# A change to a kernel

A Trainium2 kernel in raw Bass. Each change is traced through the code before it is run; then its result is given, and at the end why.

## The inputs

From the reference program:

~~~python
kernel_name = 'mk_macaron_d1_jaxref_r8_de7a00'
~~~

The reference program's inputs, by name, type and shape:

~~~text
L0_attn_x: float32 [8, 256, 128]
L0_attn_w_q: float32 [128, 128]
L0_attn_w_k: float32 [128, 128]
L0_attn_w_v: float32 [128, 128]
L0_attn_w_o: float32 [128, 128]
L0_ffn_Wg: float32 [128, 8]
L0_ffn_bg: float32 [8]
L0_ffn_W1: float32 [8, 128, 512]
L0_ffn_b1: float32 [8, 512]
L0_ffn_W2: float32 [8, 512, 128]
L0_ffn_b2: float32 [8, 128]
L0_ffn_gamma: float32 [128]
L0_ffn_beta: float32 [128]
~~~

## The kernel

This version passes the check below. Parts that the changes do not touch are left out, as marked.

~~~python
from contextlib import ExitStack
import concourse.bass as bass
import numpy as np
from concourse import mybir
F32 = mybir.dt.float32
F32R = mybir.dt.float32r
U32 = mybir.dt.uint32
ALU = mybir.AluOpType
ACT = mybir.ActivationFunctionType
AX = mybir.AxisListType
P = 128
BATCH, SEQ, D = 8, 256, 128
HEADS, HD = 16, 8
EXPERTS, HID = 8, 512
LN_EPS = 1e-5
TOKENS = BATCH * SEQ
TILES = TOKENS // P
GROUP = 512
GROUPS = TOKENS // GROUP
GT = GROUP // P
CH = HID // P
STEPS = GROUPS * EXPERTS
BT = SEQ // P
HG = 4
SLOT = P // HG
TU = 16
SU = 8
SCALE = HD ** -0.5
SMALL = 9
M0, M1 = 6, 7
class Steps:
    def __init__(self, base):
        self.base, self.n = base, 0
    def up(self):
        self.n += 1
        return 1
    def now(self):
        return self.base + self.n
GATE_STEPS = 8
CLOCK_UNITS = (0, 2, 4, 9, 10, 12)
START_SCORES, START_SCORES_T = 1, 1
def build(nc, x, w1, w2, wg, bg, b1, b2, gamma, beta, watt, rope, sel, ones_at, eye, iota8, out):
    with ExitStack() as ctx:
        def sb(name, shape, dt=F32):
            return ctx.enter_context(nc.sbuf_tensor(name, shape, dt))
        def sem(name):
            return ctx.enter_context(nc.semaphore(name))
        ps = ctx.enter_context(nc.psum_tensor("ps", [P, 8, 512], F32))
        gate_rows = nc.dram_tensor("gate_rows", [2 * GROUPS, EXPERTS, GROUP], F32, kind="Internal").ap()
# ... lines 50 to 91 left out
        acc = sb("acc", [P, GROUP])
# ... lines 93 to 123 left out
        def norm_sems(kind):
            return sem(f"{kind}_stats"), sem(f"{kind}_var_ready"), sem(f"{kind}_rstd_ready")
# ... lines 126 to 131 left out
        gt_filled, gt_copied, gt_stored, base_filled = (
            sem("gt_filled"), sem("gt_copied"), sem("gt_stored"), sem("base_filled"))
        gate_b_loaded = [sem(f"gate_b_loaded{e}") for e in range(EXPERTS)]
        tail_filled, beta_added, x_done = sem("tail_filled"), sem("beta_added"), sem("x_done")
        up_filled, gelu_done, lo_done = sem("up_filled"), sem("gelu_done"), sem("lo_done")
        down_filled, scaled, acc_done = sem("down_filled"), sem("scaled"), sem("acc_done")
# ... lines 138 to 151 left out
        def tiles(g, n=GT):
            return bass.ds(g * n, n)
        @block.sync
        def _(sp):
            def store_gates(n):
                sp.wait_ge(gt_copied, n + 1)
                sp.dma_start(gate_rows[bass.ds(n, 1), :, :].rearrange("a e n -> (a e) n"),
                             gates_t[:, :]).then_inc(gt_stored, 16)
                sp.wait_ge(gt_stored, 16 * n + 16)
            def load_gates(n, e):
                sp.dma_start(gate_b[:, e, :],
                             gate_rows[bass.ds(n, 1), e, :].broadcast_to([P, GROUP])).then_inc(gate_b_loaded[e], 16)
            def store_x(g):
                sp.wait_ge(x_done, GROUPS + g + 1)
                sp.dma_start(out[tiles(g), :, :].rearrange("t p d -> p t d"),
                             x_tok[:, tiles(g), :]).then_inc(stored, 16)
            def next_gates(phase, g):
                n = phase * GROUPS + g
                store_gates(n + 1)
                for e in range(EXPERTS):
                    sp.wait_ge(scaled, n * EXPERTS + e + 1)
                    load_gates(n + 1, e)
            sp.dma_start(x_tok[:, 0:GT, :], x[0:GT, :, :].rearrange("t p d -> p t d")).then_inc(x_loaded[0], 16)
            sp.dma_start(ident[:, :], eye).then_inc(eye_loaded, 16)
            for e in range(EXPERTS):
# ... lines 177 to 182 left out
                if e == 0:
                    for dst, src in ((wg_sb[:, :], wg), (bg_sb[:, :], bg), (b1_sb[:, :, :], b1), (b2_sb[:, :], b2),
                                     (gam[:, :], gamma), (bet[:, :], beta), (iota_sb[:, :], iota8),
                                     (rope_sb[:, :, :], rope), (shift_row[:, :], ones_at)):
                        sp.dma_start(dst, src).then_inc(small_loaded, 16)
            for phase in range(2):
                store_gates(phase * GROUPS)
                for e in range(EXPERTS):
                    if phase and e == 3:
                        sp.wait_ge(att_done, BATCH + 1)
                    load_gates(phase * GROUPS, e)
                if phase == 0:
                    next_gates(0, 0)
                    sp.wait_ge(w_split, EXPERTS)
# ... lines 197 to 209 left out
        def _(gp):
            def rstd_of(norm, i, n):
                _, var_ready, rstd_ready = norm
                gp.wait_ge(var_ready, i + 1)
                gp.tensor_tensor(rstd[:, 0:n], mv[:, 0:n, 1], eps[:, 0:n], ALU.add).then_inc(rstd_ready, 1)
                gp.wait_ge(rstd_ready, 2 * i + 1)
                gp.tensor_tensor(rstd[:, 0:n], rstd[:, 0:n], neg_half[:, 0:n], ALU.pow).then_inc(rstd_ready, 1)
            def gate_exp(n):
                gp.wait_ge(gap_ready, n + 1)
                gp.tensor_tensor(e2[:, :], euler[:, :], gap[:, :], ALU.pow).then_inc(e2_ready, 1)
            def split_low(e):
                gp.wait_ge(w_hi_done, e + 1)
                gp.tensor_tensor(w_lo[:, :, e, :], w_raw[:, :, e, :], w_hi[:, :, e, :].bitcast(F32),
                                 ALU.subtract).then_inc(w_split, 1)
            def add_beta(n, g):
                gp.wait_ge(ln_done, n + 1)
                gp.tensor_tensor(x_tok[:, tiles(g), :], x_tok[:, tiles(g), :],
                                 bet[:, :].unsqueeze(1).broadcast_to([P, GT, D]), ALU.add).then_inc(beta_added, 1)
            def low_rotated(b, p):
                gp.wait_ge(rot_hi_done, b + 1)
                gp.tensor_tensor(rot_lo[:, p, :, :], rot, rot_hi[:, p, :, :].bitcast(F32),
                                 ALU.subtract).then_inc(rot_ready, 1)
            def body(phase, g, first=False, last=False):
                n = phase * GROUPS + g
                for e in range(EXPERTS):
                    if e:
                        gp.wait_ge(scaled, n * EXPERTS + e + 1)
                        gp.wait_ge(acc_done, n * EXPERTS + e)
                        gp.tensor_tensor(acc[:, :], acc[:, :], tmp[:, e % 2, :], ALU.add).then_inc(acc_done, 1)
                    if first and e + 4 < EXPERTS:
                        split_low(e + 4)
                    if e == 0 and not (isinstance(g, int) and g == 0):
                        rstd_of(post_norm, n - 1, GT)
                    if e == 1 and not last:
                        rstd_of(pre_norm, n + 1, GT)
                    if e == 3:
                        add_beta(n, g)
                    if e == 5 and not last:
                        gate_exp(n + 1)
                    if last and phase == 0:
                        if e in (1, 3):
                            rstd_of(att_norm, e // 2, BT)
                        if e == 6:
                            low_rotated(0, 0)
                        if e == 7:
                            low_rotated(1, 1)
                if last:
                    rstd_of(post_norm, n, GT)
            def batch(b, p, norm, more):
                if more:
                    low_rotated(b + 2, p)
                if norm:
                    rstd_of(att_norm, b + 3, BT)
            gp.memset(neg_half[:, :], -0.5).then_inc(consts_set, 1)
            gp.memset(euler[:, :], float(np.exp(1.0))).then_inc(consts_set, 1)
            gp.memset(eps[:, :], LN_EPS).then_inc(consts_set, 1)
            gp.wait_ge(consts_set, 3)
            rstd_of(pre_norm, 0, GT)
            gp.wait_ge(small_loaded, 16 * SMALL)
            gp.tensor_scalar(bet[:, :], bet[:, :], 0.5, None, ALU.mult).then_inc(halved, 1)
            gp.tensor_scalar(gam[:, :], gam[:, :], 0.5, None, ALU.mult).then_inc(halved, 1)
            gp.wait_ge(halved, 2)
            split_low(0)
            gate_exp(0)
            split_low(1)
            split_low(2)
            split_low(3)
            body(0, 0, first=True)
            with gp.Fori(1, GROUPS - 1) as g:
                body(0, g)
            body(0, GROUPS - 1, last=True)
            rstd_of(att_norm, 2, BT)
            gp.wait_ge(lo_done, GROUPS * EXPERTS * CH)
            gp.memset(ring_g[:, :], 1.0).then_inc(ones_set, 1)
            gp.wait_ge(down_filled, GROUPS * EXPERTS)
            gp.memset(shift.bitcast(F32), 0.0).then_inc(shift_zeroed, 1)
            batch(0, 0, True, True)
            with gp.Fori(0, 2) as i:
                batch(2 * i + 1, 1, True, True)
                batch(2 * i + 2, 0, True, True)
            batch(5, 1, False, True)
            rstd_of(pre_norm, GROUPS, GT)
            gate_exp(GROUPS)
            body(1, 0)
            with gp.Fori(1, GROUPS - 1) as g:
                body(1, g)
            body(1, GROUPS - 1, last=True)
        @block.tensor
        def _(pe):
            def pass3(out_ap, wh, wl, vh, vl, start=True, stop=True):
                pe.matmul(out_ap, wh, vh, start=start, stop=False)
                pe.matmul(out_ap, wh, vl, start=False, stop=False)
                return pe.matmul(out_ap, wl, vh, start=False, stop=stop)
            def transpose_x(n, bank=M0):
                pe.wait_ge(ln_done, n + 1)
                for t in range(GT):
                    mm = pe.transpose(ps[:, bank, t * P:(t + 1) * P], xn[:, t, :], ident[:, :])
                mm.then_inc(xt_filled, 1)
            def router(n, bank=M1):
                pe.wait_ge(xt_copied, n + 1)
                for t in range(GT):
                    mm = pe.matmul(ps[:, bank, t * EXPERTS:(t + 1) * EXPERTS], x_t[:, t * P:(t + 1) * P],
                                   wg_sb[:, :], start=True, stop=True)
                mm.then_inc(logits_filled, 1)
            def transpose_gates(n, bank=M1):
                pe.wait_ge(gates_ready, n + 1)
                for t in range(GT):
                    mm = pe.transpose(ps[0:EXPERTS, bank, t * P:(t + 1) * P], gates[:, t, :], ident[:, :])
                mm.then_inc(gt_filled, 1)
            def base(n, g):
                pe.wait_ge(gt_copied, n + 1)
                cols = bass.ds(g * GROUP, GROUP)
                pe.matmul(ps[:, M0, :], b2_sb[:, :], gates_t[:, :], start=True, stop=False)
                pe.matmul(ps[:, M0, :], ident_r[:, :], x_hi[:, cols], start=False, stop=False)
                pe.matmul(ps[:, M0, :], ident_r[:, :], x_lo[:, cols], start=False, stop=True).then_inc(base_filled, 1)
            def up(n, g, e, split=False):
                if split:
                    pe.wait_ge(w_split, e + 1)
                if e == 0:
                    pe.wait_ge(xlo_done, n + 1)
                s = n * EXPERTS + e
                cols = bass.ds(g * GROUP, GROUP)
                for c in range(CH):
                    if not (isinstance(s, int) and s == 0):
                        pe.wait_ge(gelu_done, (s - 1) * CH + c + 1)
                    w = slice(c * P, (c + 1) * P)
                    pass3(ps[:, c, :], w_hi[:, 0, e, w], w_lo[:, 0, e, w], x_hi[:, cols], x_lo[:, cols])\
                        .then_inc(up_filled, 1)
            def down(n, e):
                s = n * EXPERTS + e
                if not (isinstance(s, int) and s < 2):
                    pe.wait_ge(scaled, s - 1)
                for c in range(CH):
                    pe.wait_ge(lo_done, s * CH + c + 1)
                    w = slice(c * P, (c + 1) * P)
                    mm = pass3(ps[:, 4 + e % 2, :], w_hi[:, 1, e, w], w_lo[:, 1, e, w],
                               g_hi[:, e % 2, c, :], g_lo[:, e % 2, c, :], c == 0, c == CH - 1)
                mm.then_inc(down_filled, 1)
            def transpose_out(n, bank=M1):
                pe.wait_ge(acc_done, EXPERTS * (n + 1))
                for t in range(GT):
                    mm = pe.transpose(ps[:, bank, t * P:(t + 1) * P], acc[:, t * P:(t + 1) * P], ident[:, :])
                mm.then_inc(tail_filled, 1)
            def a_transpose_x(b):
                pe.wait_ge(a_ln_done, b + 1)
                for t in range(BT):
                    mm = pe.transpose(ps[:, M1, t * P:(t + 1) * P], xn[:, t, :], ident[:, :])
                mm.then_inc(a_xt_filled, 1)
            def project(p, first_w):
                for m in range(2):
                    mm = pass3(ps[:, M0, m * SEQ:(m + 1) * SEQ], wa_hi[:, first_w + m, :], wa_lo[:, first_w + m, :],
                               ax_hi[:, p, :], ax_lo[:, p, :])
                return mm
            def qk(b, p):
                pe.wait_ge(a_xlo_done, b + 1)
                project(p, 0).then_inc(qk_filled, 1)
            def qk_swapped(b, p):
                pe.wait_ge(cos_done, b + 1)
                project(p, 2).then_inc(qks_filled, 1)
            def values(b, p):
                for t in range(BT):
                    rows = slice(t * P, (t + 1) * P)
                    mm = pass3(ps[:, M0, rows], ax_hi[:, p, rows], ax_lo[:, p, rows], wa_hi[:, 4, :], wa_lo[:, 4, :])
                mm.then_inc(v_filled, 1)
            def start_attention(e):
                if e == 3:
                    a_transpose_x(0)
                if e == 5:
                    pe.wait_ge(att_split, 3)
                    qk(0, 0)
                    a_transpose_x(1)
                if e == 6:
                    qk_swapped(0, 0)
                if e == 7:
                    pe.wait_ge(sin_done, 1)
                    qk(1, 1)
            def body(phase, g, first=False, last=False):
                n = phase * GROUPS + g
                for e in range(EXPERTS):
                    down(n, e)
                    if e + 2 < EXPERTS:
                        up(n, g, e + 2, first)
                    elif not last:
                        up(n + 1, g + 1, e + 2 - EXPERTS)
                    if not last:
                        if e == 3:
                            transpose_x(n + 1)
                        if e == 4:
                            router(n + 1)
                        if e == 6:
                            transpose_gates(n + 1)
                        if e == 7:
                            base(n + 1, g + 1)
                    elif phase == 0:
                        start_attention(e)
                if phase or not last:
                    transpose_out(n)
            def first_head():
                transpose_x(0)
                pe.wait_ge(small_loaded, 16 * SMALL)
                router(0)
                up(0, 0, 0, True)
                transpose_gates(0)
                base(0, 0)
                up(0, 0, 1, True)
            def second_head():
                pe.wait_ge(gt_copied, GROUPS + 1)
                up(GROUPS, 0, 0)
                base(GROUPS, 0)
                up(GROUPS, 0, 1)
            def place(b, p, g):
                if g == 0:
                    pe.wait_ge(rot_ready, b + 1)
                for m in range(2):
                    o = ps[:, M1 - g % 2, m * SEQ:(m + 1) * SEQ]
                    pe.matmul(o, sel_r[:, 2 * m, g, :], rot_hi[:, p, m, :], start=True, stop=False)
                    mm = pe.matmul(o, sel_r[:, 2 * m + 1, g, :], rot_lo[:, p, m, :], start=False, stop=True)
                mm.then_inc(sel_filled, 1)
            def keep_clock(bank, times):
                for _ in range(times):
                    pe.matmul(ps[:, bank, :], ident_r[:, :], sel_r[:, 0, :, :], start=True, stop=True)
            def scores(b, p, *us):
                for u in us:
                    pair, t, jp = u // 4, u // 2 % 2, u % 2
                    pe.wait_ge(max_done, SU * b + u + 1)
                    if u % 4 == 0:
                        pe.wait_ge(qk4_ready, 4 * b + 2 * pair + 2)
                    if isinstance(b, int) and b == 0:
                        keep_clock(2 * (u % 2), START_SCORES)
                    for gg in range(2):
                        for jj in range(2):
                            r = slice(SLOT * (2 * jp + jj), SLOT * (2 * jp + jj + 1))
                            mm = pe.matmul(ps[:, 2 * (u % 2) + jj, gg * SEQ:(gg + 1) * SEQ],
                                           qk4[r, p, 2 * pair + gg, 0, t * P:(t + 1) * P],
                                           qk4[r, p, 2 * pair + gg, 1, :], start=True, stop=True)
                    mm.then_inc(s_filled, 1)
            def place_shifted(b, p, pair):
                pe.wait_ge(shift_ready, 2 * b + pair + 1)
                for gg in range(2):
                    g = 2 * pair + gg
                    at = gg * SEQ
                    pe.matmul(ps[:, M1 - pair, at:at + SEQ], sel_r[:, 0, g, :], rot_hi[:, p, 0, :],
                              start=True, stop=False, skip_group_check=True)
                    pe.matmul(ps[:, M1 - pair, at:at + SEQ], sel_r[:, 1, g, :], rot_lo[:, p, 0, :],
                              start=False, stop=False, skip_group_check=True)
                    for t in range(BT):
                        mm = pe.matmul(ps[:, M1 - pair, at + t * P:at + (t + 1) * P],
                                       shift[:, t * 512 + g * P:t * 512 + (g + 1) * P], ident_r[:, :],
                                       start=False, stop=(t == BT - 1), skip_group_check=True)
                mm.then_inc(qs_filled, 1)
            def scores_t(b, p, *us):
                for u in us:
                    pair, t, j = u // 8, u // 4 % 2, u % 4
                    pe.wait_ge(exp_done, TU * b + u + 1)
                    if u % 8 == 0:
                        pe.wait_ge(qs_ready, 2 * b + pair + 1)
                    first = isinstance(b, int) and b == 0
                    keep_clock(4 + u % 2, START_SCORES_T if first else int(u in CLOCK_UNITS))
                    r = slice(SLOT * j, SLOT * (j + 1))
                    for gg in range(2):
                        g = 2 * pair + gg
                        mm = pe.matmul(ps[:, 4 + u % 2, gg * SEQ:(gg + 1) * SEQ],
                                       qk4[r, p, g, 1, t * P:(t + 1) * P], qs4[r, g, :], start=True, stop=True)
                    mm.then_inc(t_filled, 1)
            def weigh(b, p, pair, *parts):
                if 0 in parts:
                    pe.wait_ge(exp_done, TU * b + 8 * pair + 8 + 2)
                for part in parts:
                    gg, t = part // 2, part % 2
                    for j in range(4):
                        h = 4 * (2 * pair + gg) + j
                        mm = pe.matmul(ps[SLOT * j:SLOT * (j + 1), M0 + pair, gg * SEQ:(gg + 1) * SEQ],
                                       v4[:, p, t, h, :], prob[:, 8 * pair + 4 * t + j, gg * SEQ:(gg + 1) * SEQ],
                                       start=(t == 0), stop=(t == BT - 1))
                if 3 in parts:
                    mm.then_inc(pv_filled, 1)
            def turn_y(b, t):
                pe.wait_ge(y4_ready, 2 * b + 2)
                for g in range(HG):
                    mm = pe.transpose(ps[:, M1 - t, g * P:(g + 1) * P], y4[:, g, t * P:(t + 1) * P], ident[:, :])
                mm.then_inc(yq_filled, 1)
            def transpose_y(b):
                pe.wait_ge(y_ready, 2 * b + 2)
                for t in range(BT):
                    mm = pe.transpose(ps[:, M1, t * P:(t + 1) * P], y_tok[:, t, :], ident[:, :])
                mm.then_inc(yt_filled, 1)
            def project_out(b):
                pe.wait_ge(yt_ready, b + 1)
                for t in range(BT):
                    rows = slice(t * P, (t + 1) * P)
                    mm = pass3(ps[:, M1, rows], yt_hi[:, rows], yt_lo[:, rows], wa_hi[:, 5, :], wa_lo[:, 5, :])
                mm.then_inc(o_filled, 1)
            def batch(b, p, tail=True, place_next=True, project_next=True):
                q, last = 1 - p, not place_next
                if place_next:
                    if tail:
                        pe.wait_ge(att_done, b)
                    pe.wait_ge(qs_ready, 2 * b + 1)
                    place(b + 1, q, 0)
                if tail:
                    pe.wait_ge(y4_ready, 2 * b - 1)
                else:
                    pe.wait_ge(v_ready, 1)
                if place_next:
                    place(b + 1, q, 1)
                scores_t(b, p, 0, 1)
                if place_next:
                    scores(b + 1, q, 0)
                    place(b + 1, q, 2)
                place_shifted(b, p, 1)
                scores_t(b, p, 2)
                if place_next:
                    scores(b + 1, q, 1)
                    pe.wait_ge(qs_ready, 2 * b + 2)
                    place(b + 1, q, 3)
                scores_t(b, p, 3)
                if place_next:
                    pe.wait_ge(qk4_ready, 4 * b + 7)
                else:
                    pe.wait_ge(att_done, b)
                if project_next:
                    a_transpose_x(b + 2)
                scores_t(b, p, 4)
                if place_next:
                    scores(b + 1, q, 2)
                    pe.wait_ge(qk4_ready, 4 * b + 8)
                scores_t(b, p, 5)
                if project_next:
                    qk(b + 2, p)
                if tail:
                    weigh(b - 1, q, 1, 0)
                scores_t(b, p, 6)
                if tail:
                    weigh(b - 1, q, 1, 1)
                if place_next:
                    scores(b + 1, q, 3)
                scores_t(b, p, 7)
                if project_next:
                    qk_swapped(b + 2, p)
                if tail:
                    weigh(b - 1, q, 1, 2)
                if place_next:
                    scores(b + 1, q, 4)
                if tail:
                    weigh(b - 1, q, 1, 3)
                scores_t(b, p, 8)
# ... lines 556 to 641 left out
        def _(act):
            def copy_x(n, g, bank=M0):
                act.wait_ge(xt_filled, n + 1)
                act.activation(x_t[:, :], ps[:, bank, :], ACT.Copy)
                act.activation(x_hi[:, bass.ds(g * GROUP, GROUP)], ps[:, bank, :], ACT.Copy).then_inc(xt_copied, 1)
            def copy_gates(n, bank=M1):
                act.wait_ge(gt_filled, n + 1)
                if not (isinstance(n, int) and n == 0):
                    act.wait_ge(gt_stored, 16 * n)
                act.activation(gates_t[:, :], ps[0:EXPERTS, bank, :], ACT.Copy).then_inc(gt_copied, 1)
            def gelu(n, e):
                s = n * EXPERTS + e
                if not (isinstance(s, int) and s < 2):
                    act.wait_ge(down_filled, s - 1)
                for c in range(CH):
                    act.wait_ge(up_filled, s * CH + c + 1)
                    act.activation(g_hi[:, e % 2, c, :], ps[:, c, :], ACT.Gelu, bias=b1_sb[:, e, c:c + 1])
                    if not (isinstance(s, int) and s == 0):
                        act.wait_ge(lo_done, (s - 1) * CH + c + 1)
                    act.activation(g_full[:, c, :], ps[:, c, :], ACT.Gelu, bias=b1_sb[:, e, c:c + 1])\
                        .then_inc(gelu_done, 1)
            def a_copy_x(b, p):
                act.wait_ge(a_xt_filled, b + 1)
                act.activation(ax_hi[:, p, :], ps[:, M1, 0:SEQ], ACT.Copy).then_inc(a_xhi_done, 1)
            def body(phase, g, last=False):
                n = phase * GROUPS + g
                for e in range(EXPERTS):
                    if e + 2 < EXPERTS:
                        gelu(n, e + 2)
                    elif not last:
                        gelu(n + 1, e + 2 - EXPERTS)
                    if not last:
                        if e == 3:
                            copy_x(n + 1, g + 1)
                        if e == 6:
                            copy_gates(n + 1)
                    elif phase == 0 and e in (3, 5):
                        a_copy_x(e // 2 - 1, e // 2 - 1)
            def copy_values(b, p):
                act.wait_ge(v_filled, b + 1)
                act.activation(v4[:, p, :, :, 0:HD],
                               ps[:, M0, 0:SEQ].rearrange("p (t h c) -> p t h c", t=BT, h=HEADS),
                               ACT.Copy).then_inc(v_ready, 1)
            def copy_placed(b, p, g):
                act.wait_ge(sel_filled, 4 * b + g + 1)
                act.activation(qk4[:, p, g, :, :], ps[:, M1 - g % 2, :].rearrange("p (m n) -> p m n", m=2),
                               ACT.Identity, bias=shift_row[:, :]).then_inc(qk4_ready, 1)
            def copy_shifted(b, pair):
                act.wait_ge(qs_filled, 2 * b + pair + 1)
                act.activation(qs4[:, 2 * pair:2 * pair + 2, :],
                               ps[:, M1 - pair, :].rearrange("p (g n) -> p g n", g=2), ACT.Copy).then_inc(qs_ready, 1)
            def exps(b, *us):
                for u in us:
                    act.wait_ge(t_filled, TU * b + u + 1)
                    act.activation(prob[:, u, :], ps[:, 4 + u % 2, :], ACT.Exp, scale=SCALE).then_inc(exp_done, 1)
            def copy_weighed(b, pair):
                act.wait_ge(pv_filled, 2 * b + pair + 1)
                act.activation(y4[:, 2 * pair:2 * pair + 2, :],
                               ps[:, M0 + pair, :].rearrange("p (g n) -> p g n", g=2), ACT.Copy).then_inc(y4_ready, 1)
            def copy_y(b):
                act.wait_ge(yt_filled, b + 1)
                act.activation(yt_hi, ps[:, M1, 0:SEQ], ACT.Copy).then_inc(ythi_done, 1)
            def batch(b, p, tail=True, place_next=True, project_next=True):
                q, last = 1 - p, not place_next
                if place_next:
                    copy_placed(b + 1, q, 0)
                    copy_placed(b + 1, q, 1)
                exps(b, 0, 1)
                if place_next:
                    copy_placed(b + 1, q, 2)
                copy_shifted(b, 1)
                exps(b, 2)
                if place_next:
                    copy_placed(b + 1, q, 3)
                exps(b, 3)
                if project_next:
                    a_copy_x(b + 2, p)
                exps(b, 4, 5, 6, 7)
                if tail:
                    copy_weighed(b - 1, 1)
                exps(b, 8)
                if last:
                    copy_x(GROUPS, 0, 2)
                exps(b, 9)
                if place_next:
                    copy_values(b + 1, q)
                exps(b, 10)
                if place_next:
                    copy_shifted(b + 1, 0)
                exps(b, 11)
                if tail:
                    copy_y(b - 1)
                exps(b, 12, 13)
                copy_weighed(b, 0)
                exps(b, 14, 15)
                if last:
                    copy_gates(GROUPS, 3)
            def attention():
                copy_placed(0, 0, 0)
                copy_placed(0, 0, 1)
                copy_placed(0, 0, 2)
                copy_placed(0, 0, 3)
                act.wait_ge(ones_set, 1)
                copy_values(0, 0)
                copy_shifted(0, 0)
                batch(0, 0, tail=False)
                with act.Fori(0, 2) as i:
                    batch(2 * i + 1, 1)
                    batch(2 * i + 2, 0)
                batch(5, 1)
                batch(6, 0, project_next=False)
                batch(7, 1, place_next=False, project_next=False)
                copy_weighed(BATCH - 1, 1)
                copy_y(BATCH - 1)
            act.wait_ge(consts_set, 3)
            act.activation(rden[:, 0:GT], neg_half, ACT.Gelu)
            act.wait_ge(small_loaded, 16 * SMALL)
            copy_x(0, 0)
            gelu(0, 0)
            copy_gates(0)
            gelu(0, 1)
            with act.Fori(0, GROUPS - 1) as g:
                body(0, g)
            body(0, GROUPS - 1, last=True)
            act.sem_inc(exp_done, 2)
            act.wait_ge(att_split, 3)
            attention()
            gelu(GROUPS, 0)
            gelu(GROUPS, 1)
            body(1, 0)
            with act.Fori(1, GROUPS - 1) as g:
                body(1, g)
            body(1, GROUPS - 1, last=True)
        @block.vector
        def _(vec):
            def norm_stats(src, count, norm, i):
                stats_done, var_ready, _ = norm
                for t in range(count):
                    vec.bn_stats(stats[:, t, :], src(t)).then_inc(stats_done, 1)
                vec.wait_ge(stats_done, (i + 1) * count)
                vec.memset(pad, 0.0)
                for t in range(count):
                    aggr = vec.bn_aggr(mv[:, t, :], stats[:, t, :])
                aggr.then_inc(var_ready, 1)
            def norm_apply(dst, src, count, norm, i):
                _, var_ready, rstd_ready = norm
                vec.wait_ge(var_ready, i + 1)
                vec.wait_ge(rstd_ready, 2 * i + 2)
                for t in range(count):
                    last = vec.tensor_scalar(dst(t), src(t), mv[:, t, 0:1], rstd[:, t:t + 1],
                                             ALU.subtract, ALU.mult)
                return last
            def x_tile(g, t, n):
                return x_tok[:, bass.ds(g * n + t, 1), :].rearrange("p a d -> p (a d)")
            def norm_in(g, n, stats_part=True, apply_part=True):
                if stats_part:
                    norm_stats(lambda t: x_tile(g, t, GT), GT, pre_norm, n)
                if apply_part:
                    norm_apply(lambda t: xn[:, t, :], lambda t: x_tile(g, t, GT), GT, pre_norm, n)\
                        .then_inc(ln_done, 1)
            def low_x(n, g, bank=M0):
                vec.wait_ge(xt_copied, n + 1)
                cols = bass.ds(g * GROUP, GROUP)
                vec.tensor_tensor(x_lo[:, cols], ps[:, bank, :], x_hi[:, cols].bitcast(F32),
                                  ALU.subtract).then_inc(xlo_done, 1)
            def gating(n, first_part=True, second_part=True, bank=M1):
                iota_b = iota_sb[:, :].unsqueeze(1).broadcast_to([P, GT, EXPERTS])
                if first_part:
                    at = Steps(n * GATE_STEPS)
                    vec.wait_ge(logits_filled, n + 1)
                    vec.tensor_tensor(logits[:, :, :], ps[:, bank, 0:GT * EXPERTS].rearrange("p (t e) -> p t e", t=GT),
                                      bg_sb[:, :].unsqueeze(1).broadcast_to([P, GT, EXPERTS]),
                                      ALU.add).then_inc(gate_steps, at.up())
                    vec.wait_ge(gate_steps, at.now())
                    vec.memset(pad, 0.0)
                    for t in range(GT):
                        op = vec.max(top[:, t, :], logits[:, t, :])
                    op.then_inc(gate_steps, at.up())
                    vec.wait_ge(gate_steps, at.now())
                    vec.tensor_tensor(gap, top[:, :, 1], top[:, :, 0], ALU.subtract).then_inc(gap_ready, 1)
                    for t in range(GT):
                        op = vec.max_index(top_at[:, t, :], top[:, t, :], logits[:, t, :])
                    op.then_inc(gate_steps, at.up())
                    vec.wait_ge(gate_steps, at.now())
                    vec.tensor_copy(top_f[:, :, :], top_at[:, :, 0:2]).then_inc(gate_steps, at.up())
                    vec.wait_ge(gate_steps, at.now())
                    vec.tensor_tensor(pick1[:, :, :], iota_b, top_f[:, :, 0:1].broadcast_to([P, GT, EXPERTS]),
                                      ALU.is_equal)
                    vec.tensor_tensor(gates[:, :, :], iota_b, top_f[:, :, 1:2].broadcast_to([P, GT, EXPERTS]),
                                      ALU.is_equal)
                if second_part:
                    at = Steps(n * GATE_STEPS + 4)
                    vec.wait_ge(e2_ready, n + 1)
                    vec.tensor_scalar(share2[:, :], e2, 1.0, None, ALU.add).then_inc(gate_steps, at.up())
                    vec.wait_ge(gate_steps, at.now())
                    vec.reciprocal(share1, share2[:, :]).then_inc(gate_steps, at.up())
                    vec.wait_ge(gate_steps, at.now())
                    vec.tensor_tensor(share2[:, :], e2, share1, ALU.mult).then_inc(gate_steps, at.up())
                    vec.tensor_tensor(pick1[:, :, :], pick1[:, :, :],
                                      share1.unsqueeze(2).broadcast_to([P, GT, EXPERTS]), ALU.mult)
                    vec.wait_ge(gate_steps, at.now())
                    vec.tensor_tensor(gates[:, :, :], gates[:, :, :],
                                      share2[:, :].unsqueeze(2).broadcast_to([P, GT, EXPERTS]),
                                      ALU.mult).then_inc(gate_steps, at.up())
                    vec.wait_ge(gate_steps, at.now())
                    vec.tensor_tensor(gates[:, :, :], gates[:, :, :], pick1[:, :, :], ALU.add).then_inc(gates_ready, 1)
                    assert 4 + at.n == GATE_STEPS
            def scale_out(n, e):
                s = n * EXPERTS + e
                vec.wait_ge(down_filled, s + 1)
                vec.wait_ge(gate_b_loaded[e], 16 * n + 16)
                if not (isinstance(s, int) and s < 2):
                    vec.wait_ge(acc_done, s - 1)
                vec.tensor_tensor(tmp[:, e % 2, :], ps[:, 4 + e % 2, :], gate_b[:, e, :],
                                  ALU.mult).then_inc(scaled, 1)
                if e == 0:
                    vec.wait_ge(scaled, s + 1)
                    vec.wait_ge(base_filled, n + 1)
                    vec.tensor_tensor(acc[:, :], ps[:, M0, :], tmp[:, 0, :], ALU.add).then_inc(acc_done, 1)
            def low_g(n, e):
                s = n * EXPERTS + e
                for c in range(CH):
                    vec.wait_ge(gelu_done, s * CH + c + 1)
                    vec.tensor_tensor(g_lo[:, e % 2, c, :], g_full[:, c, :], g_hi[:, e % 2, c, :].bitcast(F32),
                                      ALU.subtract).then_inc(lo_done, 1)
            def finish(g, n, stats_part=True, apply_part=True, bank=M1):
                if stats_part:
                    vec.wait_ge(tail_filled, n + 1)
                    norm_stats(lambda t: ps[:, bank, t * P:(t + 1) * P], GT, post_norm, n)
                if apply_part:
                    norm_apply(lambda t: post[:, t, :], lambda t: ps[:, bank, t * P:(t + 1) * P],
                               GT, post_norm, n).then_inc(post_ready, 1)
                    vec.wait_ge(post_ready, n + 1)
                    vec.tensor_tensor(post[:, :, :], post[:, :, :], gam[:, :].unsqueeze(1).broadcast_to([P, GT, D]),
                                      ALU.mult).then_inc(scaled_post, 1)
                    vec.wait_ge(scaled_post, n + 1)
                    vec.wait_ge(beta_added, n + 1)
                    vec.tensor_tensor(x_tok[:, tiles(g), :], x_tok[:, tiles(g), :], post[:, :, :],
                                      ALU.add).then_inc(x_done, 1)
            def split_high(e):
                vec.wait_ge(w_loaded[e], 32)
                vec.tensor_copy(w_hi[:, :, e, :], w_raw[:, :, e, :]).then_inc(w_hi_done, 1)
            def a_norm(b, stats_part=True, apply_part=True):
                if stats_part:
                    norm_stats(lambda t: x_tile(b, t, BT), BT, att_norm, b)
                if apply_part:
                    norm_apply(lambda t: xn[:, t, :], lambda t: x_tile(b, t, BT), BT, att_norm, b)\
                        .then_inc(a_ln_done, 1)
            def a_low_x(b, p):
                vec.wait_ge(a_xhi_done, b + 1)
                vec.tensor_tensor(ax_lo[:, p, :], ps[:, M1, 0:SEQ], ax_hi[:, p, :].bitcast(F32),
                                  ALU.subtract).then_inc(a_xlo_done, 1)
            def rotate_cos(b):
                vec.wait_ge(qk_filled, b + 1)
                vec.tensor_tensor(t_cos, ps[:, M0, :].rearrange("p (m n) -> p m n", m=2),
                                  rope_sb[:, 0:1, :].broadcast_to([P, 2, SEQ]), ALU.mult).then_inc(cos_done, 1)
            def rotate_sin(b, p):
                vec.wait_ge(qks_filled, b + 1)
                vec.tensor_tensor(t_sin, ps[:, M0, :].rearrange("p (m n) -> p m n", m=2),
                                  rope_sb[:, 1:2, :].broadcast_to([P, 2, SEQ]), ALU.mult).then_inc(sin_done, 1)
                vec.wait_ge(sin_done, b + 1)
                if not (isinstance(b, int) and b == 0):
                    vec.wait_ge(rot_ready, b)
                vec.tensor_tensor(rot, t_cos, t_sin, ALU.add).then_inc(rot_sum, 1)
                vec.wait_ge(rot_sum, b + 1)
                vec.tensor_copy(rot_hi[:, p, :, :], rot).then_inc(rot_hi_done, 1)
            def maxima(b, *us):
                for u in us:
                    pair, t, jp = u // 4, u // 2 % 2, u % 2
                    vec.wait_ge(s_filled, SU * b + u + 1)
                    vec.tensor_reduce(
                        mx[:, t, :].rearrange("p (r g j) -> p r j g", r=2, g=2)[:, pair, 2 * jp:2 * jp + 2, :],
                        ps[:, 2 * (u % 2):2 * (u % 2) + 2, :].rearrange("p j (g n) -> p j g n", g=2),
                        AX.X, ALU.max).then_inc(max_done, 1)
            def start_attention(e):
                if e == 0:
                    vec.wait_ge(att_loaded, 32)
                    vec.tensor_copy(sel_r[:, :, :, :].rearrange("p a g m -> p (a g m)"), sel_raw)\
                        .then_inc(att_split, 1)
                if e == 1:
                    vec.wait_ge(x_done, GROUPS - 1)
                    a_norm(0, apply_part=False)
                if e == 2:
                    a_norm(0, stats_part=False)
                    wa_flat = wa_hi[:, :, :].rearrange("p a m -> p (a m)")
                    vec.tensor_copy(wa_flat, wa_raw).then_inc(att_split, 1)
                    vec.wait_ge(att_split, 2)
                    vec.tensor_tensor(wa_lo[:, :, :].rearrange("p a m -> p (a m)"), wa_raw,
                                      wa_flat.bitcast(F32), ALU.subtract).then_inc(att_split, 1)
                if e == 3:
                    a_norm(1, apply_part=False)
                if e == 4:
                    a_low_x(0, 0)
                    a_norm(1, stats_part=False)
                if e == 5:
                    rotate_cos(0)
                if e == 6:
                    rotate_sin(0, 0)
                    a_low_x(1, 1)
                if e == 7:
                    rotate_cos(1)
            def body(phase, g, first=False, last=False):
                n = phase * GROUPS + g
                for e in range(EXPERTS):
                    scale_out(n, e)
                    if e == 6 and not last:
                        gating(n + 1, first_part=False)
                    if e + 2 < EXPERTS:
                        low_g(n, e + 2)
                    elif not last:
                        low_g(n + 1, e + 2 - EXPERTS)
                    if first and e + 4 < EXPERTS:
                        split_high(e + 4)
                    behind = not (isinstance(g, int) and g == 0)
                    if e == 0 and behind:
                        finish(g - 1, n - 1, apply_part=False)
                    if e == 1 and behind:
                        finish(g - 1, n - 1, stats_part=False)
                    if not last:
                        if e == 1:
                            if first:
                                for later in x_loaded[1:]:
                                    vec.wait_ge(later, 16)
                            norm_in(g + 1, n + 1, apply_part=False)
                        if e == 2:
                            norm_in(g + 1, n + 1, stats_part=False)
                        if e == 4:
                            low_x(n + 1, g + 1)
                        if e == 5:
                            gating(n + 1, second_part=False)
                    elif phase == 0:
                        start_attention(e)
                if last and phase == 0:
                    rotate_sin(1, 1)
                    finish(g, n, apply_part=False, bank=3)
                    maxima(0, 0)
                    finish(g, n, stats_part=False, bank=3)
                elif last:
                    finish(g, n)
            def first_head():
                norm_in(0, 0)
                split_high(0)
                low_x(0, 0)
                split_high(1)
                split_high(2)
                vec.wait_ge(small_loaded, 16 * SMALL)
                gating(0)
                split_high(3)
                low_g(0, 0)
                low_g(0, 1)
            def negate(b, pair):
                vec.wait_ge(max_done, SU * b + 4 * pair + 4 + 2)
                vec.tensor_scalar(shift_v[:, :, 8 * pair:8 * pair + 8, 24:25].rearrange("p t h c -> p t (h c)"),
                                  mx[:, :, 8 * pair:8 * pair + 8], -1.0, None, ALU.mult).then_inc(shift_ready, 1)
            def divide(b, t):
                vec.wait_ge(yq_filled, 2 * b + t + 1)
                heads = ps[:, M1 - t, :].rearrange("p (h c) -> p h c", h=HEADS)
                if t == 1 or not (isinstance(b, int) and b == 0):
                    vec.wait_ge(y_ready, 2 * b + t)
                vec.reciprocal(rden[:, :], heads[:, :, HD]).then_inc(rden_ready, 1)
                vec.wait_ge(rden_ready, 2 * b + t + 1)
                vec.tensor_tensor(y_tok[:, t, :].rearrange("p (h c) -> p h c", h=HEADS), heads[:, :, 0:HD],
                                  rden[:, :].unsqueeze(2).broadcast_to([P, HEADS, HD]),
                                  ALU.mult).then_inc(y_ready, 1)
            def low_y(b):
                vec.wait_ge(ythi_done, b + 1)
                vec.tensor_tensor(yt_lo, ps[:, M1, 0:SEQ], yt_hi.bitcast(F32), ALU.subtract).then_inc(yt_ready, 1)
            def add_attention(b):
                vec.wait_ge(o_filled, b + 1)
                vec.tensor_tensor(x_tok[:, tiles(b, BT), :], ps[:, M1, 0:SEQ].rearrange("p (t d) -> p t d", t=BT),
                                  x_tok[:, tiles(b, BT), :], ALU.add).then_inc(att_done, 1)
            def batch(b, p, tail=True, place_next=True, project_next=True, norm=True):
                last = not place_next
                if place_next:
                    maxima(b + 1, 0, 1)
# ... lines 1017 to 1115 left out
def kernel(L0_attn_x, L0_attn_w_q, L0_attn_w_k, L0_attn_w_v, L0_attn_w_o, L0_ffn_Wg, L0_ffn_bg, L0_ffn_W1,
# ... lines 1117 to 1119 left out
    def rows(a):
        a = np.asarray(a)
        return np.ascontiguousarray(np.broadcast_to(a, (P,) + a.shape))
# ... lines 1123 to 1140 left out
    args = {n: nc.dram_tensor(n, a.shape, mybir.dt.from_np(a.dtype), kind="ExternalInput").ap()
            for n, a in arrays.items()}
    args["out"] = nc.dram_tensor("out", (TILES, P, D), F32, kind="ExternalOutput").ap()
# ... lines 1144 to 1147 left out
~~~

## The check

Each version is built for the chip and then run in the instruction-level simulator with its race detector on. The run must end, and the outputs must be finite and agree with the reference within bounds. A version can fail by a data race, a semaphore race, a deadlock, NaN or inf, wrong values, a read of memory that it has not written, or a refusal by the build. The simulator fills memory that was never written with NaN and refuses most reads of bytes that still belong to an earlier tile. The race detector takes semaphore waits and drains, with what follows from them, as order. Queue order serves between TensorE's matmuls and transposes, except in the row-tile case below; on another engine it does not order a compute instruction's write after an earlier compute instruction's read, whatever the distance. It also counts as data races, when nothing orders them, two engines on one PSUM bank and 32-partition quadrant, reads included; two matmuls from different row tiles of one tiling mode into one bank and quadrant; and two Pool instructions in which different Q7 cores both read or both write the same 16 partitions, the cores being counted from each operand's start partition. A wait on an engine's compute instruction covers its earlier compute instructions. Most reads of SBUF or PSUM bytes last written under another tensor's name are refused, padding included.

## Change 1, to the kernel above

~~~diff
--- before.py
+++ after.py
@@ -387,13 +387,15 @@
                 n = phase * GROUPS + g
                 for e in range(EXPERTS):
                     down(n, e)
+                    if e == 0 and not (isinstance(g, int) and g == 0):
+                        transpose_out(n - 1)
+                    if e == 4 and not last:
+                        transpose_x(n + 1)
                     if e + 2 < EXPERTS:
                         up(n, g, e + 2, first)
                     elif not last:
                         up(n + 1, g + 1, e + 2 - EXPERTS)
                     if not last:
-                        if e == 3:
-                            transpose_x(n + 1)
                         if e == 4:
                             router(n + 1)
                         if e == 6:
@@ -402,7 +404,7 @@
                             base(n + 1, g + 1)
                     elif phase == 0:
                         start_attention(e)
-                if phase or not last:
+                if last and phase:
                     transpose_out(n)
             def first_head():
                 transpose_x(0)
@@ -857,6 +859,8 @@
                 if e == 0:
                     vec.wait_ge(scaled, s + 1)
                     vec.wait_ge(base_filled, n + 1)
+                    if not (isinstance(n, int) and n == 0):
+                        vec.wait_ge(tail_filled, n)
                     vec.tensor_tensor(acc[:, :], ps[:, M0, :], tmp[:, 0, :], ALU.add).then_inc(acc_done, 1)
             def low_g(n, e):
                 s = n * EXPERTS + e
~~~

### Trace

1. The diff, in order.
   - PE `body`, after `down(n, 0)`: `transpose_out(n - 1)` when g is not the int 0. It reads `acc`, writes bank 7 (`M1`), waits on `acc_done` and increments `tail_filled`.
   - PE `body`: `transpose_x(n + 1)` (reads `xn`, writes bank 6) moves from after `up(n, 5)` to between `down(n, 4)` and `up(n, 6)`.
   - PE `body` end: `transpose_out(n)` remains only for `last and phase`.
   - Vector `scale_out`, e == 0: `tail_filled >= n` before `acc` is overwritten, except at int n = 0.

2. Is every transpose still made once? In phase 0, body 1 makes tile 0, body 2 tile 1 and body 3 (last) tile 2. Tile 3 was not made by the old body either, since `phase or not last` was false there; it belongs to the omitted part, and `finish(..., bank=3)` consumes it. In phase 1, body g=0 skips, g=1 to 3 make n=4,5,6, and the end of the last makes n=7. This needs g=0 traced as a Python int. The PE loop headers are left out; the printed vector `behind` test and the Pool and ACT phase 1 loops use that split. Nothing printed contradicts it.

3. Does the `tail_filled` count fit? At n=1 the wait is 1, and `transpose_out(0)` makes 1. At n=3 it is 3, made by `transpose_out(2)`. At n=4 it is 4, which `finish(3)` had already waited for with `tail_filled, n + 1`. At n=7 it is 7. All match.

4. Can the new place deadlock? At n=1, `transpose_out(0)` waits `acc_done >= 8`. The eighth increment is Pool's e=7 add of group 0, needing `scaled >= 8` and `acc_done >= 7`. `scaled` = 8 comes from `scale_out(0,7)`, after `down(0,7)`, already issued. The vector's next wait is `down_filled >= 9`, from `down(1,0)`, ahead of the transpose. Then it waits for `tail_filled >= 1`, which does not depend on that vector add. `up(1,2)`, `gelu(1,2)` and `low_g(1,2)` are only delayed. No cycle.

5. Is `acc` safe? Formerly `down_filled >= 8n+1` covered the transpose, since it preceded `down(n,0)`. That cover is lost. The vector write of `acc` now follows `vec.wait_ge(tail_filled, n)`, attached to the last transpose, and the Trainium skill's TensorE page says matmuls complete in program order. Pool's e=1 add needs `acc_done >= 8n+1`, behind that write. `acc_done` cannot pass 8n before the PE wait is met, so no foreign increment can satisfy it. At n=4, step 3's wait covers tile 3.

6. Is bank 7 free at the new write? The prior users for group n are router(n), read by `gating`, and `transpose_gates(n)`, read by ACT. `base(n)` waits `gt_copied >= n+1` earlier on PE, and `gates_ready` covers the gating read. The next writer is router(n+1) at e=4. It follows `transpose_x(n+1)` with `ln_done >= n+2`, given by the vector at e=2, after `finish(n-1)` read bank 7 at e=0 and 1. In the phase 0 last body, `a_transpose_x(0)` at e=3 waits `a_ln_done >= 1`, also after `finish(2)`. At the end of phase 1, `transpose_out(7)` waits `acc_done >= 64`, which follows `scale_out(7,7)`, past `finish(6)`.

7. Does moving `transpose_x` stall a loop? ACT at e=3 runs `gelu(n,5)`, then `copy_x` waits for `xt_filled`. PE reaches the transpose after `down(n,4)`, whose `lo_done` values come from `low_g(n,4)` at vector e=2, with gelu(n,4) at ACT e=2. Its `scaled >= 8n+3` comes from `scale_out(n,2)`. `ln_done` comes from vector e=2. Then `up(n,6)` needs gelu(n,5), ahead of `copy_x`, and `gelu(n,6)` needs `down_filled >= 8n+5`, already issued. Router follows `up(n,6)`. The chain closes.

8. Is bank 6 free there? Its last reader is the vector `acc` add at e=0, before `ln_done` n+2. `base(n+1)` at e=7 follows `up(n+1,0)`, which waits `xlo_done >= n+2`. `xn` is rewritten only after `low_x`, behind `xt_copied`. Closed.

9. Other reuse: `tmp[:,0,:]` at e=0 is guarded by `acc_done >= 8n-1`, Pool's e=6 add, and `tmp[:,1,:]` at e=1 by `acc_done >= 8n`. The banks of `up` and `down` keep their waits. No operand shape changed.

10. The riskiest access is the vector overwrite of `acc` against the delayed transpose, and the new `tail_filled` wait closes it. What remains is the omitted PE loop split of step 2. The forecast is a pass.

Verdict before the run: it passes the check (chance of passing: 88 in 100).

### Result

The version passed the check.

## Why change 1 passed

A near version failed with a data race:

~~~text
RaceCondition: Single-core race (core 0)
WRITE(acc) without proper synchronization with prior op READ(acc) which is PE instruction #259, but this WRITE is only synchronized with PE instructions through #258.
Prior Instruction I-1100 :  PE Matmult wait:S[acc_done]>=R[PE_tmp_1068] out=[dt.float32@ps_set+3584:[[4096, 128], [1, 128]]] in=[dt.float32@ident_set:[[128, 128], [1, 128]], dt.float32@acc_set:[[512, 128], [1, 128]]] start_tensor_calc=True stop_tensor_calc=True is_transpose=True tile_size=(128, 128) tile_position=(0, 0) 
[cut]
~~~

From that version to this one:

~~~diff
--- before.py
+++ after.py
@@ -860,4 +860,6 @@
                     vec.wait_ge(scaled, s + 1)
                     vec.wait_ge(base_filled, n + 1)
+                    if not (isinstance(n, int) and n == 0):
+                        vec.wait_ge(tail_filled, n)
                     vec.tensor_tensor(acc[:, :], ps[:, M0, :], tmp[:, 0, :], ALU.add).then_inc(acc_done, 1)
             def low_g(n, e):
~~~

Transposing the previous group after `down(n, 0)` could most easily break `acc`. The transpose reads `acc` on PE while the vector engine's e == 0 `tensor_tensor(acc[:, :], ...)` overwrites it for the next group. The old order put `transpose_out(n - 1)` ahead of `down(n, 0)`, so `down_filled >= 8n + 1` also covered the transposes. After the move that wait stops one step short.

The near version shows this: the `acc` write is synchronised only "through #258", while PE instruction #259, with its wait on `acc_done`, reads `acc` and writes `ps`. The four transposes come straight after `down`, so #258 is likely the last matmul of `down`.

The only differing lines are the guard and `vec.wait_ge(tail_filled, n)`. `transpose_out(n - 1)` raises `tail_filled` to n on its last transpose, so the wait covers all four reads. At n = 1 it asks for 1 after `acc_done >= 8` has released PE. The eighth increment is Pool's e = 7 add of group 0, so no cycle forms.

The deciding rule is the check's: a wait on an engine's compute instruction covers that engine's earlier compute instructions. The Trainium skill's in-order completion of matmuls agrees.

The trace in hindsight. The forecast was right. Step 5 decided it: it saw that `down_filled >= 8n+1` lost its cover of the transposes and closed the gap with `tail_filled`. The near version's race confirms that. The counts of steps 3 and 4 recount correctly: the waits are 1, 3, 4 and 7 at n = 1, 3, 4 and 7, and `acc_done >= 8` precedes the first moved transpose. One sentence of step 4 is false as written: after `scale_out(0, 7)` the vector's next waits are those of `low_g(1, 1)` on `gelu_done`, and only then `down_filled >= 9`. Its conclusion stands, because `up(1, 1)` is issued before `down(1, 0)` and of `down_filled` `gelu(1, 1)` needs only `>= 8`, so neither depends on the moved transpose.

Step 2 rested on left-out lines, the PE loop headers, where g = 0 of each phase must be a Python int. The pass settles that doubt, along with the deadlock doubts of steps 4 and 7 and the bank 6 and 7 doubts of steps 6 and 8, for the simulator only; the chip was not run.

To carry over. When a compute instruction's read is moved past the instruction whose semaphore covered it, recheck the next writer of that buffer on the other engine: it needs a wait that covers the moved read, as one on the read's own increment or on a later compute instruction of its engine does, and that increment must not depend on the waiting write.
